# A change to a kernel

A Trainium2 kernel in raw Bass. Each change is traced through the code before it is run; then its result is given, and at the end why.

## The inputs

The reference program's inputs, by name, type and shape:

~~~text
L0_attn_a_hidden_states: float32 [8, 512, 128]
L0_attn_a_q_w: float32 [128, 128]
L0_attn_a_k_w: float32 [128, 128]
L0_attn_a_v_w: float32 [128, 128]
L0_attn_a_b_w: float32 [4, 128]
L0_attn_a_q_cw: float32 [128, 4]
L0_attn_a_k_cw: float32 [128, 4]
L0_attn_a_v_cw: float32 [128, 4]
L0_attn_a_fir_short_w: float32 [4, 32, 5]
L0_attn_a_fir_long_w: float32 [4, 32, 64]
L0_attn_a_mlp1_w: float32 [128, 144]
L0_attn_a_mlp1_b: float32 [128]
L0_attn_a_mlp2_w: float32 [4, 128]
L0_attn_a_mlp2_b: float32 [4]
L0_attn_a_logit_temp: float32 [1]
L0_attn_a_conv_res_logit: float32 [4]
L0_attn_a_norm_w: float32 [32]
L0_attn_a_o_w: float32 [128, 128]
L0_attn_b_WQ: float32 [128, 128]
L0_attn_b_WK: float32 [128, 128]
L0_attn_b_WV: float32 [128, 128]
L0_attn_b_WO: float32 [128, 128]
L0_ffn_w_router: float32 [128, 32]
L0_ffn_w_gate: float32 [32, 128, 128]
L0_ffn_w_up: float32 [32, 128, 128]
L0_ffn_w_down: float32 [32, 128, 128]
~~~

## The kernel

This version passes the check below. Parts that the changes do not touch are left out, as marked.

~~~python
from contextlib import ExitStack
import numpy as np
import concourse.bass as bass
from concourse import mybir
F32 = mybir.dt.float32
BF16 = mybir.dt.bfloat16
I32 = mybir.dt.int32
ALU = mybir.AluOpType
ACT = mybir.ActivationFunctionType
AX = mybir.AxisListType
P = 128
B, L, D = 8, 512, 128
T = B * L
NT = T // P
TB = L // P
H, DK = 4, 32
C = 32
G = T // C
GB = L // C
TAPS = 4
PROB_FLOOR = 0.02
KL = 64
LN_EPS = 1e-5
RING = 4
class Jobs:
    def __init__(self):
        self.n = 0
        self.named = {}
    def next(self, *name):
        i = self.n
        self.n += 1
        if name:
            self.named[name] = i
        return i
    def done(self, *name):
        return self.named[name] + 1
def rows(dram, cols):
    return dram.rearrange("(t p) d -> p t d", p=P)
def attn_a(nc, sems, s_x, x_in, x_out, w, cst):
    NTR = 8
    ctx = ExitStack()
    with ctx:
        R = ctx.enter_context(nc.sbuf_tensor("a_regions", [P, 11, 4096], F32))
        xnT = ctx.enter_context(nc.sbuf_tensor("a_xnT", [P, B, L + TAPS - 1], F32))
        def reg(i, n=1):
            return R[:, i:i + n, :].rearrange("p a b -> p (a b)")
        small = lambda name, shape, dt=F32: ctx.enter_context(nc.sbuf_tensor("a_" + name, shape, dt))
        ident = small("ident", [P, P])
# ... lines 49 to 55 left out
        masks = small("masks", [P, 3, C])
        wbig = small("wbig", [P, 3, P])
        hdr = small("hdr", [P, 16])
        X = reg(9).rearrange("p (t d) -> p t d", t=NT)
        xn = reg(10).rearrange("p (t d) -> p t d", t=NT)
        stats6 = reg(6)[:, 0:NT * 6].rearrange("p (t s) -> p t s", s=6)
        WC = reg(8)[:, 0:12 * P].rearrange("p (s j c) -> p s j c", s=3, j=TAPS)
        CWB = reg(7)[:, 12 * P:24 * P].rearrange("p (s j c) -> p s j c", s=3, j=TAPS)
        WQKV = reg(7)[:, 24 * P:27 * P].rearrange("p (s c) -> p s c", s=3)
        bwT = reg(7)[:, 27 * P:27 * P + H]
        VT = reg(3)
        VH = reg(4).rearrange("p (g d) -> p g d", d=DK)
        vE = reg(5).rearrange("p (t c) -> p t c", c=P)
        vO = reg(6).rearrange("p (t c) -> p t c", c=P)
        FT = reg(1, 2).rearrange("p (r t c) -> p r t c", r=2, t=NT)
        TR = reg(9, 2).rearrange("p (r c f m) -> p r c f m", r=NTR, c=8, f=2)
        LS = reg(9).rearrange("p (g d) -> p g d", d=DK)
        LLG = reg(10).rearrange("p (g d) -> p g d", d=DK)
        KQ = reg(1, 2).rearrange("p (g s c) -> p g s c", s=2, c=C)
        VK = reg(5, 2).rearrange("p (g s c) -> p g s c", s=2, c=C)
        AK = reg(7, 2).rearrange("p (g s c) -> p g s c", s=2, c=C)
        MS = reg(3).rearrange("p (g c) -> p g c", c=C)
        ME = reg(0).rearrange("p (h r c) -> p h r c", h=H, r=C)
        TI = reg(3).rearrange("p (r h c) -> p h r c", h=H, r=C)
        TIr = reg(3).rearrange("p (r n) -> p r n", r=C)
        TMP = reg(5).rearrange("p (h n) -> p h n", h=H)
        TT = reg(0).rearrange("p (g c) -> p g c", c=C)
        AT = reg(3).rearrange("p (g c) -> p g c", c=C)
        SS = reg(0).rearrange("p (g c) -> p g c", c=C)
        DH = reg(3).rearrange("p (g c) -> p g c", c=C)
        QKH = reg(6).rearrange("p (i s g c) -> p i s g c", i=4, s=2, c=C)
        w1s = small("w1s", [P, H, P])
        w2p = small("w2p", [P, DK])
        NW = 8 + 3 + 2 * H + 1 + H
        XS = [LS, LLG, DH, VH]
        SQX = [AK[:, :, 1, :], VK[:, :, 1, :], AK[:, :, 1, :], AK[:, :, 1, :]]
        ST = KQ[:, :, 0, :]
        STT = VK[:, :, 1, :]
        H1 = [reg(0)[:, i * L:(i + 1) * L] for i in range(8)]
        LG = reg(2).rearrange("p (g s) -> p g s", s=DK)
        OH = reg(1).rearrange("p (g d) -> p g d", d=DK)
        O2 = reg(7).rearrange("p (g d) -> p g d", d=DK)
        OSQ = LLG
        OT = reg(9)
        OSCR = reg(7)[:, 3584:4096]
        groups = ((0, 4), (4, 6), (6, 8))
        XR = xnT[:, :, :].rearrange("p b l -> p (b l)")[:, 0:T].rearrange("p (t d) -> p t d", d=D)
# ... lines 103 to 105 left out
        PR = sm[:, 0:512].rearrange("p (g k) -> p g k", k=4)
        R1, R2 = sm[:, 512:512 + G], sm[:, 640:640 + G]
        O3 = sm[:, 1024:1536].rearrange("p (g d) -> p g d", d=DK)
        w1x, bw, flip = (wbig[:, i, :] for i in range(3))
        banks_a = [ctx.enter_context(nc.psum_tensor(f"a_pa{i}", [P, 512], F32)) for i in range(RING)]
        banks_v = [ctx.enter_context(nc.psum_tensor(f"a_pv{i}", [P, 512], F32)) for i in range(RING)]
        sem = lambda name: sems.enter_context(nc.semaphore("a_" + name))
        pe_a, pe_v = sem("pe_a"), sem("pe_v")
        act_job, dve_job = sem("act_job"), sem("dve_job")
        s_w, s_out = sem("s_w"), sem("s_out")
        s_t = [sem(f"s_t{i}") for i in range(NTR)]
        s_pad, s_bw, s_wc, s_ln, s_sd, s_rs = (sem(n) for n in ("pad", "bw", "wc", "ln", "sd", "rs"))
        s_vo, s_voz, s_sq, s_nrm, s_kh, s_dve, s_pool, s_beta, s_vk, s_msb, s_el, s_elp, s_tz = (
            sem(n) for n in ("vo", "voz", "sq", "nrm", "kh", "dve", "pool", "beta", "vk", "msb", "el", "elp", "tz"))
        s_beta0, s_beta1, s_scan, s_kt, s_ss, s_rd, s_bk, s_r2 = (sem(n) for n in ("beta0", "beta1", "scan", "kt", "ss", "rd", "bk", "r2"))
        s_st, s_sqx, s_l2, s_stt, s_hdr2, s_e, s_ex, s_mix, s_ms, s_rms, s_o, s_oT, s_w1s, s_elim, s_bst, s_p, s_pl, s_o2 = (
            sem(n) for n in ("st", "sqx", "l2", "stt", "hdr2", "e", "ex", "mix", "ms", "rms", "o", "oT", "w1s", "elim", "bst", "p", "pl", "o2"))
        JA, JV = Jobs(), Jobs()
        NSLAB = P // 8
        block = ctx.enter_context(nc.Block())
        def eliminate(eng, hs, chain, last):
            n = hs.stop - hs.start
            eng.wait_ge(act_job, JA.done("me", C // 4 - 1))
            eng.wait_ge(s_tz, 1)
            for j in range(C - 1):
                r, c = C - 1 - j, j + 1
                tmp = TMP[:, hs, 0:r * c].rearrange("p h (r c) -> p h r c", c=c)
                if j:
                    eng.wait_ge(chain, 2 * j)
                eng.tensor_tensor(tmp, ME[:, hs, j + 1:C, j:j + 1].to_broadcast([P, n, r, c]),
                                  TI[:, hs, j:j + 1, 0:c].to_broadcast([P, n, r, c]), ALU.mult).then_inc(chain, 1)
                eng.wait_ge(chain, 2 * j + 1)
                ins = eng.tensor_tensor(TI[:, hs, j + 1:C, 0:c], TI[:, hs, j + 1:C, 0:c], tmp, ALU.add)
                if j < C - 2:
                    ins.then_inc(chain, 1)
            ins.then_inc(last, 1)
        def gate_pe(pe, bank_a, bank_v):
            def logits(b):
                bank = bank_v("lg", b)
                pe.wait_ge(act_job, JA.done("h1", b, H - 1))
                for h in range(H):
                    mm = pe.matmul(bank[DK * h:DK * h + DK, :], w2p[:, :], H1[(b * H + h) % 8], start=True, stop=True)
                mm.then_inc(pe_v, 1)
            for b in range(B):
                for h in range(H):
# ... lines 151 to 153 left out
                    pe.matmul(bank[:, :], w1x, xnT[:, b, TAPS - 1:], start=True, stop=False)
                    pe.matmul(bank[:, :], w1s[:, h, :], STT[:, b * GB:(b + 1) * GB, :], start=False, stop=True).then_inc(pe_a, 1)
                if b:
                    logits(b - 1)
            logits(B - 1)
            for b in range(B):
                bank = bank_v("o", b)
                pe.wait_ge(s_oT, b + 1)
                for j in range(TB):
                    t = b * TB + j
                    mm = pe.matmul(bank[:, j * P:(j + 1) * P], OT[:, t * P:(t + 1) * P], wo[:, :], start=True, stop=True)
                mm.then_inc(pe_v, 1)
        def gate_act(act, bank, copy):
            act.wait_ge(act_job, JA.done("ku", B - 1))
            act.wait_ge(pe_a, JA.done("ku", B - 1))
# ... lines 169 to 189 left out
            def exps(n):
                b0, b1 = groups[n]
                gs = slice(b0 * GB, b1 * GB)
                act.wait_ge(s_e, n + 1)
                act.activation(PR[:, gs, :], PR[:, gs, :], ACT.Exp, scale=hdr[:, 10:11]).then_inc(s_ex, 1)
            def squares(n):
                b0, b1 = groups[n]
                for b in range(b0, b1):
                    gs = slice(b * GB, b * GB + GB)
                    act.wait_ge(s_mix, b + 1)
                    act.activation(OSQ[:, gs, :], OH[:, gs, :], ACT.Square).then_inc(s_o, 1)
                act.wait_ge(s_ms, n + 1)
                act.activation(R1[:, b0 * GB:b1 * GB], R1[:, b0 * GB:b1 * GB], ACT.Sqrt, bias=eps[:, 0:1], scale=1.0 / DK).then_inc(s_rms, 1)
# ... lines 203 to 215 left out
        def gate_pool(pool):
            pool.wait_ge(dve_job, JV.done("scan", GB - 2))
            pool.memset(ST[:, :, 16:], 0.0).then_inc(s_bst, 1)
            for b in range(B):
# ... lines 220 to 225 left out
                pool.tensor_tensor(O2[:, gs, :], XS[1][:, gs, :], PR[:, gs, 1:2].to_broadcast([P, GB, DK]), ALU.mult).then_inc(s_pl, 1)
                pool.tensor_tensor(O3, XS[3][:, gs, :], PR[:, gs, 3:4].to_broadcast([P, GB, DK]), ALU.mult).then_inc(s_pl, 1)
                pool.wait_ge(s_pl, 2 * b + 2)
                pool.tensor_tensor(O2[:, gs, :], O2[:, gs, :], O3, ALU.add).then_inc(s_o2, 1)
        @block.tensor
        def _(pe):
            def bank_a(*name):
                i = JA.next(*name)
                if i >= RING:
                    pe.wait_ge(act_job, i - RING + 1)
                return banks_a[i % RING]
            def bank_v(*name):
                i = JV.next(*name)
                if i >= RING:
                    pe.wait_ge(dve_job, i - RING + 1)
                return banks_v[i % RING]
            pe.wait_ge(s_w, 16 * NW)
            for b in range(B):
                bank = bank_a("xnT", b)
                for j in range(TB):
                    pe.wait_ge(s_ln, b * TB + j + 1)
                    mm = pe.transpose(bank[:, j * P:(j + 1) * P], xn[:, b * TB + j, :], ident[:, :])
                mm.then_inc(pe_a, 1)
            pe.wait_ge(s_wc, 2)
            pe.wait_ge(s_pad, 3)
            for b in range(B):
                bank = bank_a("v", b)
                pe.wait_ge(act_job, JA.done("xnT", b))
                for j in range(TAPS):
                    mm = pe.matmul(bank[:, :], WC[:, 2, j, :], xnT[:, b, j:j + L], start=j == 0, stop=j == TAPS - 1)
                mm.then_inc(pe_a, 1)
            pe.wait_ge(s_bw, 1)
            for b in range(B):
                bank = bank_v("beta", b)
                pe.matmul(bank[:, :], bw, xnT[:, b, TAPS - 1:], start=True, stop=True).then_inc(pe_v, 1)
            for b in range(B):
                bank = bank_a("vE", b)
                pe.wait_ge(act_job, JA.done("v", b))
                for j in range(TB):
                    t = b * TB + j
                    mm = pe.transpose(bank[:, j * P:(j + 1) * P], VT[:, t * P:(t + 1) * P], ident[:, :])
                mm.then_inc(pe_a, 1)
            pe.wait_ge(s_voz, 1)
            pe.wait_ge(s_vo, 32)
            for s in range(NSLAB):
                bank = bank_a("fir", s)
                pe.wait_ge(s_t[s % NTR], 16 * (s // NTR + 1))
                for c in range(8):
                    for half in range(2):
                        mm = pe.matmul(bank[:, (2 * c + half) * NT:(2 * c + half + 1) * NT],
                                       TR[:, s % NTR, c, :, :].rearrange("p f m -> p (f m)"), (vO, vE)[half][:, :, 8 * s + c],
                                       start=True, stop=True)
                mm.then_inc(pe_a, 1)
            pe.wait_ge(act_job, JA.done("fir", NSLAB - 1))
            for k in range(2 * B):
                bank = bank_v("firT", k)
                for j in range(4):
                    mm = pe.transpose(bank[:, j * P:(j + 1) * P], FT[:, j % 2, 2 * k + j // 2, :], flip)
                mm.then_inc(pe_v, 1)
            for b in range(B):
                for s in range(2):
                    bank = bank_a("kq", s, b)
                    for j in range(TAPS):
                        mm = pe.matmul(bank[:, :], WC[:, 1 - s, j, :], xnT[:, b, j:j + L], start=j == 0, stop=j == TAPS - 1)
                    mm.then_inc(pe_a, 1)
            for q in range(G // 8):
                bank = bank_v("kk", q)
                pe.wait_ge(act_job, JA.done("kq", 1, q // 2))
                for g in range(8 * q, 8 * q + 8):
                    for h in range(H):
                        e = slice(DK * h, DK * h + DK)
                        mm = pe.matmul(bank[e, (g % 8) * 64:(g % 8) * 64 + 64], KQ[e, g, 0, :],
                                       KQ[e, g, :, :].rearrange("p s c -> p (s c)"), start=True, stop=True)
                mm.then_inc(pe_v, 1)
            pe.wait_ge(s_msb, B)
            for q in range(C // 4):
# ... lines 302 to 340 left out
            for i in range(1, GB - 1):
# ... lines 342 to 346 left out
                for b in range(B):
                    for h in range(H):
                        e = slice(DK * h, DK * h + DK)
                        mm = pe.matmul(bank[e, b * C:(b + 1) * C], AT[e, b * GB + i, :], SS[e, b * GB + i, :],
                                       start=True, stop=True)
                mm.then_inc(pe_v, 1)
            pe.wait_ge(dve_job, JV.done("scan", GB - 2))
            for b in range(B):
                bank = bank_v("dh", b)
                for i in range(GB):
                    g = b * GB + i
                    for h in range(H):
# ... lines 359 to 362 left out
                        mm = pe.matmul(o, AK[e, g, 0, :], VK[e, g, 0, :], start=i == 0, stop=True)
                mm.then_inc(pe_v, 1)
            gate_pe(pe, bank_a, bank_v)
        @block.sync
        def _(sp):
            xr = rows(x_in, D)
            for i in range(B):
                sp.dma_start(X[:, i * TB:(i + 1) * TB, :], xr[:, i * TB:(i + 1) * TB, :]).then_inc(s_x[i], 16)
            sp.dma_start(ident[:, :], cst["ident"]).then_inc(s_w, 16)
            sp.dma_start(flip, cst["flip"]).then_inc(s_w, 16)
            sp.dma_start(masks[:, :, :], cst["masks"]).then_inc(s_w, 16)
            sp.dma_start(WQKV, w["qkvT"]).then_inc(s_w, 16)
            sp.dma_start(CWB.rearrange("p s j c -> p (s j c)"),
                         bass.AP(tensor=w["cw"].tensor, offset=0, ap=[[0, P], [1, 12 * P]])).then_inc(s_w, 16)
            sp.dma_start(bwT, w["bT"]).then_inc(s_w, 16)
            sp.dma_start(w1x, w["w1xT"]).then_inc(s_w, 16)
            sp.dma_start(wo[:, :], w["oT"]).then_inc(s_w, 16)
            sp.dma_start(w2p[:, 0:4], w["w2T"]).then_inc(s_w, 16)
            sp.dma_start(hdr[:, 0:4], bass.AP(tensor=w["b2"].tensor, offset=0, ap=[[0, P], [1, 4]])).then_inc(s_w, 16)
            sp.dma_start(hdr[:, 4:5], bass.AP(tensor=w["temp"].tensor, offset=0, ap=[[0, P], [1, 1]])).then_inc(s_w, 16)
            for h in range(H):
                e = slice(DK * h, DK * h + DK)
                sp.dma_start(hdr[e, 5:6], bass.AP(tensor=w["res"].tensor, offset=h, ap=[[0, DK], [1, 1]])).then_inc(s_w, 16)
                sp.dma_start(hdr[e, 6:7], w["norm"]).then_inc(s_w, 16)
            sp.dma_start(hdr[:, 7:8], w["b1"]).then_inc(s_w, 16)
            sp.wait_ge(s_w1s, 1)
            for h in range(H):
                sp.dma_start(w1s[DK * h:DK * h + 16, h, :], w["w1sT"]).then_inc(s_w, 16)
            for s in range(NSLAB):
                if s == 0:
                    sp.wait_ge(s_ln, NT)
                elif s == NTR // 2:
                    sp.wait_ge(pe_a, JA.done("xnT", B - 1))
                elif s >= NTR:
                    sp.wait_ge(pe_a, JA.done("fir", s - NTR))
                src = bass.AP(tensor=w["fir"].tensor, offset=8 * s * 2 * 192,
                              ap=[[1, P], [192, 16], [1, 64]])
                sp.dma_start(TR[:, s % NTR, :, :, :].rearrange("p c f m -> p (c f) m"), src).then_inc(s_t[s % NTR], 16)
            sp.wait_ge(pe_v, JV.done("lg", B - 1))
            for b in range(B):
                sp.dma_start(XR[:, b * TB:(b + 1) * TB, :], xr[:, b * TB:(b + 1) * TB, :]).then_inc(s_x[b], 16)
            xo = rows(x_out, D)
            for b in range(B):
                sp.wait_ge(dve_job, JV.done("o", b))
# ... lines 407 to 409 left out
        def _(pool):
# ... lines 411 to 414 left out
            pool.memset(w1s[:, :, :], 0.0).then_inc(s_w1s, 1)
            pool.memset(xnT[:, :, 0:TAPS - 1], 0.0).then_inc(s_pad, 2)
            pool.wait_ge(s_w, 16 * NW)
            for s in range(3):
                for j in range(TAPS):
                    ins = pool.tensor_tensor(WC[:, s, j, :], WQKV[:, s, :], CWB[:, s, j, :], ALU.mult)
            ins.then_inc(s_wc, 2)
            pool.wait_ge(s_sd, 1)
            pool.memset(vO[0:64, :, :].rearrange("p (b j) c -> p b j c", j=TB)[:, :, 0, :], 0.0).then_inc(s_voz, 1)
            pool.wait_ge(act_job, JA.done("vE", B - 1))
            pool.dma_start(vO[64:128, :, :], vE[0:64, :, :]).then_inc(s_vo, 16)
            pool.dma_start(vO[0:64, :, :].rearrange("p (b j) c -> p b j c", j=TB)[:, :, 1:, :],
                           vE[64:128, :, :].rearrange("p (b j) c -> p b j c", j=TB)[:, :, 0:TB - 1, :]).then_inc(s_vo, 16)
            pool.wait_ge(s_bk, 1)
            for b in range(B):
                gs = slice(b * GB, b * GB + GB)
                pool.wait_ge(dve_job, JV.done("kk", 2 * b + 1))
                pool.tensor_tensor(MS[:, gs, :], MS[:, gs, :], bk[:, 1, gs].to_broadcast([P, GB, C]),
                                   ALU.mult).then_inc(s_msb, 1)
# ... lines 434 to 444 left out
        def _(act):
            jobs = Jobs()
            def bank(name, *rest):
                i = jobs.next()
                assert JA.named[(name, *rest)] == i, (name, rest)
                act.wait_ge(pe_a, i + 1)
                return banks_a[i % RING]
            def copy(out, in_):
                return act.activation(out, in_, ACT.Copy)
            act.wait_ge(s_pad, 3)
            act.wait_ge(s_sd, 1)
            act.activation(rstd[:, :], mv[:, :, 1], ACT.Sqrt, bias=eps[:, 0:1]).then_inc(s_rs, 1)
            for b in range(B):
                copy(xnT[:, b, TAPS - 1:], bank("xnT", b)[:, :]).then_inc(act_job, 1)
            for b in range(B):
                act.activation(VT[:, b * L:(b + 1) * L], bank("v", b)[:, :], ACT.Silu).then_inc(act_job, 1)
            for b in range(B):
                copy(vE[:, b * TB:(b + 1) * TB, :].rearrange("p t c -> p (t c)"), bank("vE", b)[:, :]).then_inc(act_job, 1)
            for s in range(NSLAB):
                src = bank("fir", s)[:, :].rearrange("p (c r t) -> p c r t", c=8, r=2)
                for half in range(2):
                    ins = copy(FT[:, half, :, 8 * s:8 * s + 8].rearrange("p t c -> p c t"), src[:, :, half, :])
                ins.then_inc(act_job, 1)
            act.wait_ge(s_beta0, 1)
            act.activation(beta[:, :], beta[:, :], ACT.Sigmoid).then_inc(s_beta1, 1)
            act.wait_ge(pe_v, JV.done("firT", 2 * B - 1))
            for b in range(B + 1):
                if b < B:
                    for s in range(2):
                        act.activation(KQ[:, b * GB:(b + 1) * GB, s, :],
                                       bank("kq", s, b)[:, :].rearrange("p (g c) -> p g c", c=C), ACT.Silu).then_inc(act_job, 1)
                if b:
# ... lines 477 to 486 left out
            def ku(b):
                copy(KQ[:, b * GB:(b + 1) * GB, 0, :], bank("ku", b)[:, :].rearrange("p (g c) -> p g c", c=C)).then_inc(act_job, 1)
            for q in range(G // 8):
                copy(VK[:, 8 * q:8 * q + 8, :, :].rearrange("p g s c -> p (g s c)"), bank("uw", q)[:, :]).then_inc(act_job, 1)
            for b in range(B):
                ku(b)
            gate_act(act, bank, copy)
        @block.vector
        def _(dve):
            jobs = Jobs()
            link_n = [0]
            def link(ins):
                link_n[0] += 1
                ins.then_inc(s_dve, 1)
                dve.wait_ge(s_dve, link_n[0])
            def bank(name, *rest):
                i = jobs.next()
                assert JV.named[(name, *rest)] == i, (name, rest)
                dve.wait_ge(pe_v, i + 1)
                return banks_v[i % RING]
            bc = lambda ap, n=GB: ap.to_broadcast([P, n, C])
# ... lines 508 to 517 left out
            for t in range(NT):
                dve.tensor_scalar(xn[:, t, :], X[:, t, :], mv[:, t, 0:1], rstd[:, t:t + 1], ALU.subtract, ALU.mult).then_inc(s_ln, 1)
            dve.wait_ge(s_w, 16 * NW)
            dve.tensor_copy(bw.rearrange("p (h r) -> p h r", h=H), bwT.to_broadcast([P, H, DK])).then_inc(s_bw, 1)
            for b in range(B):
                if b:
# ... lines 524 to 527 left out
            dve.tensor_copy(beta[:, :], beta[:, :]).then_inc(s_beta0, 1)
            for b in range(B):
                dve.wait_ge(act_job, JA.done("v", b))
                dve.transpose(VH[:, b * GB:(b + 1) * GB, :].rearrange("p g d -> p (g d)"), VT[:, b * L:(b + 1) * L])
            dve.wait_ge(s_beta1, 1)
            dve.tensor_scalar(beta[:, :], beta[:, :], 1e-6, None, ALU.max).then_inc(s_beta, 1)
            for k in range(2 * B):
                src = bank("firT", k)[:, :].rearrange("p (r f m) -> p r f m", r=4, f=2)
                for f in range(2):
                    ins = dve.transpose((LLG, LS)[f][:, 8 * k:8 * k + 8, :].rearrange("p (r i) d -> p r (i d)", i=2), src[:, :, f, :])
                ins.then_inc(dve_job, 1)
            for b in range(B + 1):
                gs = slice(b * GB, b * GB + GB)
                if b < B:
                    dve.wait_ge(act_job, JA.done("kq", 1, b))
                    if b >= 4:
                        dve.wait_ge(s_rd, b - 3)
# ... lines 545 to 561 left out
            for q in range(G // 8):
                gs = slice(8 * q, 8 * q + 8)
                kk = bank("kk", q)[:, :].rearrange("p (g s c) -> p g s c", g=8, s=2)
                dve.tensor_tensor(MS[:, gs, :], kk[:, :, 0, :], masks[:, 0:1, :].to_broadcast([P, 8, C]), ALU.mult)
                dve.tensor_tensor(AK[:, gs, 0, :], kk[:, :, 1, :], masks[:, 1:2, :].to_broadcast([P, 8, C]), ALU.mult).then_inc(dve_job, 1)
            dve.wait_ge(pe_a, JA.done("me", C // 4 - 1))
            link(dve.memset(reg(3), 0.0))
# ... lines 569 to 572 left out
            for q in range(G // 8):
                gs = slice(8 * q, 8 * q + 8)
                qa = bank("qa", q)[:, :].rearrange("p (g s c) -> p g s c", g=8, s=2)
                dve.tensor_tensor(KQ[:, gs, 1, :], KQ[:, gs, 1, :], qa[:, :, 0, :], ALU.subtract)
                dve.tensor_tensor(AT[:, gs, :], masks[:, 2:3, :].to_broadcast([P, 8, C]), qa[:, :, 1, :], ALU.subtract).then_inc(dve_job, 1)
                if q == 0:
                    dve.wait_ge(dve_job, JV.done("kk", G // 8 - 1))
# ... lines 580 to 678 left out
E_ = 32
F = 128
CAP = -(-T * 5 // (4 * E_))
SLOTS = E_ * CAP
CH = 4
CT = CH * CAP // P
def moe(nc, sems, s_x, x0, x_in, x_out, w, cst, xbuf, ybuf, tag, first):
    ctx = ExitStack()
    with ctx:
        sb = lambda name, shape, dt=F32: ctx.enter_context(nc.sbuf_tensor(f"{tag}_{name}", shape, dt))
        sem = lambda name: sems.enter_context(nc.semaphore(f"{tag}_{name}"))
        X, XT = sb("X", [P, NT, D]), sb("XT", [P, NT, D])
        tr = sb("tr", [P, SLOTS])
        wg, wu, wd = (sb(n, [P, E_, F]) for n in ("wg", "wu", "wd"))
        BR = sb("BR", [P, SLOTS // P, D])
        YA, YB = sb("YA", [P, E_, D]), sb("YB", [CAP - P, E_, D])
        GY = BR[:, 0:NT, :]
        wr, ident, eps = sb("wr", [P, E_]), sb("ident", [P, P]), sb("eps", [P, 1])
# ... lines 697 to 700 left out
        LG, EX = sb("LG", [P, NT, E_]), sb("EX", [P, NT, E_])
        OH, PO = sb("OH", [P, NT, E_], BF16), sb("PO", [P, NT, E_], BF16)
# ... lines 703 to 707 left out
        banks_a = [ctx.enter_context(nc.psum_tensor(f"{tag}_pa{i}", [P, 512], F32)) for i in range(RING)]
        banks_v = [ctx.enter_context(nc.psum_tensor(f"{tag}_pv{i}", [P, 512], F32)) for i in range(RING)]
        pe_a, pe_v, act_job, dve_job = (sem(n) for n in ("pe_a", "pe_v", "act_job", "dve_job"))
        s_gy = [sem(f"gy{b}") for b in range(B)]
        s_c, s_w, s_z, s_zf, s_sd, s_rs, s_ln, s_dve, s_bf, s_lg, s_ex, s_oh, s_idx, s_sc, s_sg, s_y, s_xs, s_out = (
            sem(n) for n in ("c", "w", "z", "zf", "sd", "rs", "ln", "dve", "bf", "lg", "ex", "oh", "idx", "sc", "sg", "y", "xs", "out"))
        JA, JV = Jobs(), Jobs()
# ... lines 715 to 717 left out
            def bank_a(*name):
                i = JA.next(*name)
                if i >= RING:
                    pe.wait_ge(act_job, i - RING + 1)
                return banks_a[i % RING]
            def bank_v(*name):
                i = JV.next(*name)
                if i >= RING:
                    pe.wait_ge(dve_job, i - RING + 1)
                return banks_v[i % RING]
# ... lines 728 to 749 left out
            def down(e):
                if e % 2 == 0:
                    down.bank = bank_a("y", e // 2)
                o = (e % 2) * 2 * D
                pe.wait_ge(dve_job, JV.done("gu", e))
                pe.matmul(down.bank[:, o:o + D], hT[:, e % 4, 0:P], wd[:, e, :], start=True, stop=True)
                mm = pe.matmul(down.bank[0:CAP - P, o + D:o + 2 * D], hT[:, e % 4, P:CAP], wd[:, e, :], start=True, stop=True)
                if e % 2:
                    mm.then_inc(pe_a, 1)
            def turn(c):
                pe.wait_ge(s_x[c], x0 + 32)
                for k in range(0, CT, 4):
                    bank = bank_a("bt", c, k)
                    for j in range(k, min(k + 4, CT)):
                        mm = pe.transpose(bank[:, (j - k) * P:(j - k + 1) * P], BR[:, CT * c + j, :], ident[:, :])
                    mm.then_inc(pe_a, 1)
# ... lines 766 to 828 left out
            def bank(name, *rest):
                i = jobs.next()
                assert JA.named[(name, *rest)] == i, (name, rest)
                act.wait_ge(pe_a, i + 1)
                return banks_a[i % RING]
            def copy(out, in_):
                return act.activation(out, in_, ACT.Copy)
# ... lines 836 to 842 left out
            def turn(c):
                for k in range(0, CT, 4):
                    n = min(4, CT - k) * P
                    if c == 0 and k == 0:
                        act.wait_ge(pe_v, JV.done("lg", 1))
                    copy(tr[:, (c * CT + k) * P:(c * CT + k) * P + n], bank("bt", c, k)[:, 0:n]).then_inc(act_job, 1)
            def y(q):
                src = bank("y", q)[:, :].rearrange("p (e s d) -> p e s d", e=2, s=2)
                copy(YA[:, 2 * q:2 * q + 2, :], src[:, :, 0, :])
                copy(YB[:, 2 * q:2 * q + 2, :], src[0:CAP - P, :, 1, :]).then_inc(act_job, 1)
# ... lines 853 to 867 left out
            def link(ins):
                link_n[0] += 1
                ins.then_inc(s_dve, 1)
                dve.wait_ge(s_dve, link_n[0])
            def bank(name, *rest):
                i = jobs.next()
                assert JV.named[(name, *rest)] == i, (name, rest)
                dve.wait_ge(pe_v, i + 1)
                return banks_v[i % RING]
# ... lines 877 to 941 left out
HB, DB = 16, D // 16
CLAMP = 1e5
Q_PART = (0, 0, 1, 1, 0, 2)
K_PART = (0, 1, 0, 1, 2, 0)
NTERM = len(Q_PART)
MAXROW = NTERM * DB
SEC = (0, 512, 896, 1152)
PW = 1280
def attn_b(nc, sems, s_x, x0, x_in, x_out, w, cst, stack):
    ctx = ExitStack()
    with ctx:
        sb = lambda name, shape, dt=F32: ctx.enter_context(nc.sbuf_tensor(f"b_{name}", shape, dt))
        sem = lambda name: sems.enter_context(nc.semaphore(f"b_{name}"))
        X = sb("X", [P, NT, D])
        xn, xnT = sb("xn", [P, 2 * TB, D]), sb("xnT", [P, 2, L])
        wp = sb("wp", [P, 5, D])
        rope = sb("rope", [P, 4, L])
        WO = sb("WO", [P, D])
        ident, eps = sb("ident", [P, P]), sb("eps", [P, 1])
        identb, mqf, mq, mk = sb("identb", [P, P], BF16), sb("mqf", [P, 2, P]), sb("mq", [P, P], BF16), sb("mk", [P, P], BF16)
        mv, stats6, rstd = sb("mv", [P, NT, 2]), sb("stats6", [P, NT, 6]), sb("rstd", [P, NT])
        RT = sb("RT", [P, 2, 2, L])
        PS = sb("PS", [P, 2, 2, 3, L], BF16)
        QS, KS = sb("QS", [P, 2, HB, L], BF16), sb("KS", [P, 2, HB, L], BF16)
        zr = sb("zr", [3, L], BF16)
        VX = sb("VX", [P, 3, TB, HB, 32])
        PB = sb("PB", [P, 8, PW])
        MX, MR = sb("MX", [P, TB, HB]), sb("MR", [P, TB, HB])
        N3 = sb("N3", [P, TB, 3, HB], BF16)
        NMT = sb("NMT", [3 * HB, L], BF16)
        OT, RC, OTK, OTT = sb("OT", [P, 2, L]), sb("RC", [P, TB, 4]), sb("OTK", [P, TB, D]), sb("OTT", [P, L])
        banks_a = [ctx.enter_context(nc.psum_tensor(f"b_pa{i}", [P, 512], F32)) for i in range(RING)]
        banks_v = [ctx.enter_context(nc.psum_tensor(f"b_pv{i}", [P, 512], F32)) for i in range(RING)]
        pe_a, pe_v, act_job, dve_job = (sem(n) for n in ("pe_a", "pe_v", "act_job", "dve_job"))
        (s_c, s_set, s_cb, s_sd, s_rs, s_ln, s_dve, s_pool, s_ps, s_nm, s_cp, s_cd, s_qz, s_vx, s_out) = (
            sem(n) for n in ("c", "set", "cb", "sd", "rs", "ln", "dve", "pool", "ps", "nm", "cp", "cd", "qz", "vx", "out"))
# ... lines 978 to 980 left out
        JA, JV = Jobs(), Jobs()
        NC = 5
        LOADS = 16 * (2 * NTERM + 1)
# ... lines 984 to 1007 left out
        def load(sp, b):
            s = b % 2
            sp.wait_ge(s_st[s], 32 * (b // 2 + 1))
            sp.wait_ge(s_set, 3)
            sp.wait_ge(s_qz, 1)
            if b >= 2:
                sp.wait_ge(pe_a, JA.done("sc", b - 2, HB - 1, 2))
            for t in range(NTERM):
                e = slice(DB * t, DB * t + DB)
                for k, (S, part) in enumerate(((QS, Q_PART), (KS, K_PART))):
                    sp.dma_start(S[e, s, :, :], stack[s, k, part[t]].rearrange("(h d) t -> d h t", d=DB)).then_inc(s_ld[s], 16)
            sp.dma_start(QS[MAXROW:MAXROW + 3, s, :, :], zr[:, None, :].to_broadcast([3, HB, L])).then_inc(s_ld[s], 16)
# ... lines 1020 to 1022 left out
            def bank_a(*name):
                i = JA.next(*name)
                if i >= RING:
                    pe.wait_ge(act_job, i - RING + 1)
                return banks_a[i % RING]
            def bank_v(*name):
                i = JV.next(*name)
                if i >= RING:
                    pe.wait_ge(dve_job, i - RING + 1)
                return banks_v[i % RING]
# ... lines 1033 to 1153 left out
            def link(ins):
                link_n[0] += 1
                ins.then_inc(s_pool, 1)
                pool.wait_ge(s_pool, link_n[0])
            def clamp(n):
                b, h = n // HB, n % HB
                pool.wait_ge(act_job, JA.done("sc", b, h, 0))
                e = PB[:, h % 8, 0:512]
                pool.tensor_scalar(e, e, 1.0, None, ALU.min).then_inc(s_cp, 1)
# ... lines 1163 to 1182 left out
            def bank(name, *rest):
                i = jobs.next()
                assert JA.named[(name, *rest)] == i, (name, rest)
                act.wait_ge(pe_a, i + 1)
                return banks_a[i % RING]
            def copy(out, in_):
                return act.activation(out, in_, ACT.Copy)
# ... lines 1190 to 1223 left out
        def _(dve):
            jobs = Jobs()
            link_n = [0]
            def link(ins):
                link_n[0] += 1
                ins.then_inc(s_dve, 1)
                dve.wait_ge(s_dve, link_n[0])
            def bank(name, *rest):
                i = jobs.next()
                assert JV.named[(name, *rest)] == i, (name, rest)
                dve.wait_ge(pe_v, i + 1)
                return banks_v[i % RING]
            def clamp(n):
                b, h = n // HB, n % HB
                dve.wait_ge(act_job, JA.done("sc", b, h, 2))
                e = PB[:, h % 8, 512:PW]
                dve.tensor_scalar(e, e, 1.0, None, ALU.min).then_inc(s_cd, 1)
# ... lines 1241 to 1252 left out
            for step, b, i in steps():
# ... lines 1254 to 1283 left out
                elif step == "norm":
# ... lines 1285 to 1290 left out
                    dve.tensor_tensor(OTK[:, :, 4 * DB * i:4 * DB * (i + 1)].rearrange("p t (j d) -> p t j d", j=4),
                                      src[:, :, :, 0:DB], RC[:, :, :].to_broadcast([P, TB, 4, DB]), ALU.mult).then_inc(dve_job, 1)
                elif step == "out":
                    xb = X[:, b * TB:(b + 1) * TB, :].rearrange("p t d -> p (t d)")
                    dve.tensor_tensor(xb, xb, bank("out", b)[:, :], ALU.add).then_inc(dve_job, 1)
def layers(nc, x_in, x_out, wa, wb, wf, ca, cb, cf):
    x1, x2, x3 = (nc.dram_tensor(f"x{i}", [T, D], F32).ap() for i in (1, 2, 3))
    xbuf = nc.dram_tensor("xbuf", [SLOTS + T, D], F32).ap()
    ybuf = nc.dram_tensor("ybuf", [SLOTS + 1, D], F32).ap()
    stack = nc.dram_tensor("stack", [2, 2, 3, P, L], BF16).ap()
    with ExitStack() as sems:
        s_x = [sems.enter_context(nc.semaphore(f"batch{b}")) for b in range(B)]
        attn_a(nc, sems, s_x, x_in, x1, wa, ca)
        moe(nc, sems, s_x, 32, x1, x2, wf, cf, xbuf, ybuf, "f1", True)
        attn_b(nc, sems, s_x, 64, x2, x3, wb, cb, stack)
        moe(nc, sems, s_x, 80, x3, x_out, wf, cf, xbuf, ybuf, "f2", False)
def kernel(**inputs):
    import concourse.bacc as _bacc
    from concourse.bass_utils import run_bass_kernel_spmd as _run
    x = np.ascontiguousarray(inputs["L0_attn_a_hidden_states"]).reshape(T, D)
    a = {n[len("L0_attn_a_"):]: np.asarray(v) for n, v in inputs.items() if n.startswith("L0_attn_a_")}
    b = {n[len("L0_attn_b_"):]: np.asarray(v) for n, v in inputs.items() if n.startswith("L0_attn_b_")}
    f = {n[len("L0_ffn_w_"):]: np.asarray(v) for n, v in inputs.items() if n.startswith("L0_ffn_w_")}
    fir = np.zeros((P, 2, 3 * KL), np.float32)
    fir[:, 0, KL:2 * KL] = a["fir_long_w"].reshape(P, KL)
    fir[:, 1, 2 * KL - 5:2 * KL] = a["fir_short_w"].reshape(P, 5)
    swap = np.arange(D) ^ 1
    weights = {
        "a": {"qkvT": np.stack([a["q_w"].T, a["k_w"].T, a["v_w"].T], axis=1),
              "cw": np.stack([a["q_cw"].T, a["k_cw"].T, a["v_cw"].T]),
              "bT": a["b_w"].T, "w1xT": a["mlp1_w"][:, :D].T, "w1sT": a["mlp1_w"][:, D:].T,
              "oT": a["o_w"].T, "fir": fir, "w2T": a["mlp2_w"].T, "b2": a["mlp2_b"],
# ... lines 1323 to 1330 left out
    turns = np.float32(10000.0) ** -(((p % DB) // 2).astype(np.float32) / np.float32(DB // 2))
    angle = np.arange(L, dtype=np.float32)[None] * turns
    cos, sin = np.cos(angle), np.sin(angle) * np.where(p % 2 == 0, -1.0, 1.0)
    later = np.where(q > p, -1e30, 0.0)
    ident = p == q
    constants = {
        "a": {"ident": ident, "flip": q == 64 * (p // 64) + 63 - p % 64,
              "masks": np.stack([-1.0 * (r > c), 1.0 * (c >= r), 1.0 * (c == r)], axis=1)},
        "b": {"ident": ident, "causal": np.stack([later, later.T], axis=1),
              "rope": np.stack([cos / np.sqrt(DB), sin / np.sqrt(DB), cos, sin], axis=1)},
        "f": {"ident": ident, "tri": p <= q, "rank": np.tile(np.arange(E_, 0, -1), (P, 1)),
              "dump": SLOTS + p + P * np.arange(NT)[None]},
    }
    nc = _bacc.Bacc("TRN2", target_bir_lowering=False, num_devices=1)
    arrays = {}
    def given(name, array):
        arrays[name] = np.ascontiguousarray(array)
        return nc.dram_tensor(name, array.shape, mybir.dt.from_np(array.dtype), kind="ExternalInput").ap()
# ... lines 1349 to 1351 left out
    out = nc.dram_tensor("out_0_dram", (T, D), F32, kind="ExternalOutput").ap()
# ... lines 1353 to 1356 left out
~~~

## The check

Each version is built for the chip and then run in the instruction-level simulator with its race detector on. The run must end, and the outputs must be finite and agree with the reference within bounds. A version can fail by a data race, a semaphore race, a deadlock, NaN or inf, wrong values, a read of memory that it has not written, or a refusal by the build. The simulator fills memory that was never written with NaN and refuses most reads of bytes that still belong to an earlier tile.

## Change 1, to the kernel above

~~~diff
--- before.py
+++ after.py
@@ -37,7 +37,7 @@
 def rows(dram, cols):
     return dram.rearrange("(t p) d -> p t d", p=P)
 def attn_a(nc, sems, s_x, x_in, x_out, w, cst):
-    NTR = 8
+    NTR = 4
     ctx = ExitStack()
     with ctx:
         R = ctx.enter_context(nc.sbuf_tensor("a_regions", [P, 11, 4096], F32))
@@ -65,10 +65,10 @@
         bwT = reg(7)[:, 27 * P:27 * P + H]
         VT = reg(3)
         VH = reg(4).rearrange("p (g d) -> p g d", d=DK)
+        v0 = reg(9).rearrange("p (t c) -> p t c", c=P)
         vE = reg(5).rearrange("p (t c) -> p t c", c=P)
         vO = reg(6).rearrange("p (t c) -> p t c", c=P)
-        FT = reg(1, 2).rearrange("p (r t c) -> p r t c", r=2, t=NT)
-        TR = reg(9, 2).rearrange("p (r c f m) -> p r c f m", r=NTR, c=8, f=2)
+        TR = reg(1, 2).rearrange("p (r h d n) -> p r h d n", r=NTR, h=H, d=4)
         LS = reg(9).rearrange("p (g d) -> p g d", d=DK)
         LLG = reg(10).rearrange("p (g d) -> p g d", d=DK)
         KQ = reg(1, 2).rearrange("p (g s c) -> p g s c", s=2, c=C)
@@ -121,7 +121,7 @@
         s_st, s_sqx, s_l2, s_stt, s_hdr2, s_e, s_ex, s_mix, s_ms, s_rms, s_o, s_oT, s_w1s, s_elim, s_bst, s_p, s_pl, s_o2 = (
             sem(n) for n in ("st", "sqx", "l2", "stt", "hdr2", "e", "ex", "mix", "ms", "rms", "o", "oT", "w1s", "elim", "bst", "p", "pl", "o2"))
         JA, JV = Jobs(), Jobs()
-        NSLAB = P // 8
+        NSLAB = DK // 4
         block = ctx.enter_context(nc.Block())
         def eliminate(eng, hs, chain, last):
             n = hs.stop - hs.start
@@ -265,23 +265,23 @@
                     t = b * TB + j
                     mm = pe.transpose(bank[:, j * P:(j + 1) * P], VT[:, t * P:(t + 1) * P], ident[:, :])
                 mm.then_inc(pe_a, 1)
+            for b in range(B):
+                bank = bank_a("vR", b)
+                pe.wait_ge(act_job, JA.done("vE", b))
+                pe.matmul(bank[:, :], flip, v0[:, b * TB:(b + 1) * TB, :].rearrange("p t c -> p (t c)"),
+                          start=True, stop=True).then_inc(pe_a, 1)
             pe.wait_ge(s_voz, 1)
             pe.wait_ge(s_vo, 32)
             for s in range(NSLAB):
-                bank = bank_a("fir", s)
                 pe.wait_ge(s_t[s % NTR], 16 * (s // NTR + 1))
-                for c in range(8):
-                    for half in range(2):
-                        mm = pe.matmul(bank[:, (2 * c + half) * NT:(2 * c + half + 1) * NT],
-                                       TR[:, s % NTR, c, :, :].rearrange("p f m -> p (f m)"), (vO, vE)[half][:, :, 8 * s + c],
-                                       start=True, stop=True)
-                mm.then_inc(pe_a, 1)
-            pe.wait_ge(act_job, JA.done("fir", NSLAB - 1))
-            for k in range(2 * B):
-                bank = bank_v("firT", k)
-                for j in range(4):
-                    mm = pe.transpose(bank[:, j * P:(j + 1) * P], FT[:, j % 2, 2 * k + j // 2, :], flip)
-                mm.then_inc(pe_v, 1)
+                for half in range(2):
+                    bank = bank_v("fir", s, half)
+                    for d in range(4):
+                        for h in range(H):
+                            mm = pe.matmul(bank[DK * h:DK * h + DK, d * P:(d + 1) * P],
+                                           (vO, vE)[half][:, :, DK * h + 4 * s + d], TR[:, s % NTR, h, d, :],
+                                           start=True, stop=True)
+                    mm.then_inc(pe_v, 1)
             for b in range(B):
                 for s in range(2):
                     bank = bank_a("kq", s, b)
@@ -389,15 +389,11 @@
             for h in range(H):
                 sp.dma_start(w1s[DK * h:DK * h + 16, h, :], w["w1sT"]).then_inc(s_w, 16)
             for s in range(NSLAB):
-                if s == 0:
-                    sp.wait_ge(s_ln, NT)
-                elif s == NTR // 2:
-                    sp.wait_ge(pe_a, JA.done("xnT", B - 1))
-                elif s >= NTR:
-                    sp.wait_ge(pe_a, JA.done("fir", s - NTR))
-                src = bass.AP(tensor=w["fir"].tensor, offset=8 * s * 2 * 192,
-                              ap=[[1, P], [192, 16], [1, 64]])
-                sp.dma_start(TR[:, s % NTR, :, :, :].rearrange("p c f m -> p (c f) m"), src).then_inc(s_t[s % NTR], 16)
+                if s >= NTR:
+                    sp.wait_ge(pe_v, JV.done("fir", s - NTR, 1))
+                src = bass.AP(tensor=w["fir"].tensor, offset=16 * s * 2 * 3 * KL,
+                              ap=[[1, P], [3 * KL, 2 * 4 * H], [1, KL]])
+                sp.dma_start(TR[:, s % NTR].rearrange("p h d (f m) -> p (h d f) m", f=2), src).then_inc(s_t[s % NTR], 16)
             sp.wait_ge(pe_v, JV.done("lg", B - 1))
             for b in range(B):
                 sp.dma_start(XR[:, b * TB:(b + 1) * TB, :], xr[:, b * TB:(b + 1) * TB, :]).then_inc(s_x[b], 16)
@@ -420,11 +416,11 @@
                     ins = pool.tensor_tensor(WC[:, s, j, :], WQKV[:, s, :], CWB[:, s, j, :], ALU.mult)
             ins.then_inc(s_wc, 2)
             pool.wait_ge(s_sd, 1)
-            pool.memset(vO[0:64, :, :].rearrange("p (b j) c -> p b j c", j=TB)[:, :, 0, :], 0.0).then_inc(s_voz, 1)
-            pool.wait_ge(act_job, JA.done("vE", B - 1))
-            pool.dma_start(vO[64:128, :, :], vE[0:64, :, :]).then_inc(s_vo, 16)
-            pool.dma_start(vO[0:64, :, :].rearrange("p (b j) c -> p b j c", j=TB)[:, :, 1:, :],
-                           vE[64:128, :, :].rearrange("p (b j) c -> p b j c", j=TB)[:, :, 0:TB - 1, :]).then_inc(s_vo, 16)
+            pool.memset(vO[64:128, :, :].rearrange("p (b j) c -> p b j c", j=TB)[:, :, 0, :], 0.0).then_inc(s_voz, 1)
+            pool.wait_ge(act_job, JA.done("vR", B - 1))
+            pool.dma_start(vO[0:64, :, :], vE[64:128, :, :]).then_inc(s_vo, 16)
+            pool.dma_start(vO[64:128, :, :].rearrange("p (b j) c -> p b j c", j=TB)[:, :, 1:, :],
+                           vE[0:64, :, :].rearrange("p (b j) c -> p b j c", j=TB)[:, :, 0:TB - 1, :]).then_inc(s_vo, 16)
             pool.wait_ge(s_bk, 1)
             for b in range(B):
                 gs = slice(b * GB, b * GB + GB)
@@ -458,16 +454,13 @@
                 copy(xnT[:, b, TAPS - 1:], bank("xnT", b)[:, :]).then_inc(act_job, 1)
             for b in range(B):
                 act.activation(VT[:, b * L:(b + 1) * L], bank("v", b)[:, :], ACT.Silu).then_inc(act_job, 1)
-            for b in range(B):
-                copy(vE[:, b * TB:(b + 1) * TB, :].rearrange("p t c -> p (t c)"), bank("vE", b)[:, :]).then_inc(act_job, 1)
-            for s in range(NSLAB):
-                src = bank("fir", s)[:, :].rearrange("p (c r t) -> p c r t", c=8, r=2)
-                for half in range(2):
-                    ins = copy(FT[:, half, :, 8 * s:8 * s + 8].rearrange("p t c -> p c t"), src[:, :, half, :])
-                ins.then_inc(act_job, 1)
+            act.wait_ge(s_ln, NT)
+            for name, dst in (("vE", v0), ("vR", vE)):
+                for b in range(B):
+                    copy(dst[:, b * TB:(b + 1) * TB, :].rearrange("p t c -> p (t c)"), bank(name, b)[:, :]).then_inc(act_job, 1)
             act.wait_ge(s_beta0, 1)
             act.activation(beta[:, :], beta[:, :], ACT.Sigmoid).then_inc(s_beta1, 1)
-            act.wait_ge(pe_v, JV.done("firT", 2 * B - 1))
+            act.wait_ge(pe_v, JV.done("fir", NSLAB - 1, 1))
             for b in range(B + 1):
                 if b < B:
                     for s in range(2):
@@ -531,11 +524,14 @@
                 dve.transpose(VH[:, b * GB:(b + 1) * GB, :].rearrange("p g d -> p (g d)"), VT[:, b * L:(b + 1) * L])
             dve.wait_ge(s_beta1, 1)
             dve.tensor_scalar(beta[:, :], beta[:, :], 1e-6, None, ALU.max).then_inc(s_beta, 1)
-            for k in range(2 * B):
-                src = bank("firT", k)[:, :].rearrange("p (r f m) -> p r f m", r=4, f=2)
-                for f in range(2):
-                    ins = dve.transpose((LLG, LS)[f][:, 8 * k:8 * k + 8, :].rearrange("p (r i) d -> p r (i d)", i=2), src[:, :, f, :])
-                ins.then_inc(dve_job, 1)
+            dve.wait_ge(pe_a, JA.done("vR", B - 1))
+            for s in range(NSLAB):
+                for half in range(2):
+                    src = bank("fir", s, half)[:, :].rearrange("p (d f m) -> p d f m", d=4, f=2)
+                    for f in range(2):
+                        dst = (LLG, LS)[f].rearrange("p (t r i) d -> p r d i t", r=2, i=2)
+                        ins = dve.transpose(dst[:, half, 4 * s:4 * s + 4], src[:, :, f, :])
+                    ins.then_inc(dve_job, 1)
             for b in range(B + 1):
                 gs = slice(b * GB, b * GB + GB)
                 if b < B:
@@ -1311,9 +1307,10 @@
     a = {n[len("L0_attn_a_"):]: np.asarray(v) for n, v in inputs.items() if n.startswith("L0_attn_a_")}
     b = {n[len("L0_attn_b_"):]: np.asarray(v) for n, v in inputs.items() if n.startswith("L0_attn_b_")}
     f = {n[len("L0_ffn_w_"):]: np.asarray(v) for n, v in inputs.items() if n.startswith("L0_ffn_w_")}
-    fir = np.zeros((P, 2, 3 * KL), np.float32)
-    fir[:, 0, KL:2 * KL] = a["fir_long_w"].reshape(P, KL)
-    fir[:, 1, 2 * KL - 5:2 * KL] = a["fir_short_w"].reshape(P, 5)
+    fir = np.zeros((H, DK // 4, 4, 2, 3 * KL), np.float32)
+    fir[..., 0, KL - 1:2 * KL - 1] = a["fir_long_w"].reshape(H, DK // 4, 4, KL)[..., ::-1]
+    fir[..., 1, KL - 1:KL + 4] = a["fir_short_w"].reshape(H, DK // 4, 4, 5)[..., ::-1]
+    fir = fir.transpose(1, 0, 2, 3, 4).reshape(P, 2, 3 * KL)
     swap = np.arange(D) ^ 1
     weights = {
         "a": {"qkvT": np.stack([a["q_w"].T, a["k_w"].T, a["v_w"].T], axis=1),
@@ -1334,8 +1331,7 @@
     later = np.where(q > p, -1e30, 0.0)
     ident = p == q
     constants = {
-        "a": {"ident": ident, "flip": q == 64 * (p // 64) + 63 - p % 64,
-              "masks": np.stack([-1.0 * (r > c), 1.0 * (c >= r), 1.0 * (c == r)], axis=1)},
+        "a": {"ident": ident, "flip": p + q == P - 1, "masks": np.stack([-1.0 * (r > c), 1.0 * (c >= r), 1.0 * (c == r)], axis=1)},
         "b": {"ident": ident, "causal": np.stack([later, later.T], axis=1),
               "rope": np.stack([cos / np.sqrt(DB), sin / np.sqrt(DB), cos, sin], axis=1)},
         "f": {"ident": ident, "tri": p <= q, "rank": np.tile(np.arange(E_, 0, -1), (P, 1)),
~~~

### Trace

1. The hunks, in order.
- `NTR` 8 → 4: four `s_t` semaphores and four `TR` slots.
- New `v0` in `reg(9)`; `FT` removed; `TR` moves from `reg(9, 2)` to `reg(1, 2)`.
- `NSLAB` 16 → 8.
- PE: eight new `"vR"` jobs on `banks_a`; `"fir"` moves to `banks_v` with 16 jobs and swapped operands; `"firT"` and its `act_job` wait removed.
- SP: the waits on `s_ln` and `pe_a` removed; slot reuse waits on `pe_v`; new source pattern.
- Pool: the halves of `vO` swap; the wait names `"vR"`.
- ACT: new wait on `s_ln`; `"vE"` lands in `v0`, `"vR"` in `vE`; `"fir"` copies removed; the wait before `KQ` names `"fir"`.
- DVE: new wait on `pe_a`; transposes from the `"fir"` banks into strided `LLG`, `LS`.
- Host: `fir` reversed, shifted and reordered; `flip` reverses all 128 rows.

2. Shapes and bounds. `reg(1, 2)` holds 8192 floats; 4 slots × 4 × 4 × n gives n = 128 = 2 × 64. One slab moves [128, 32, 64] on both sides. The offsets are 0, 6144, ..., 43008. The last element read is 43008 + 127 + 31·192 + 63 = 49150, inside the 49152 elements of `fir`. No allocation grows.

3. Does the early load of `TR` hit live data? Slabs 0 to 3 are now issued with no wait of their own. The printed names on regions 1 and 2 are `KQ`, `ST`, `OH` and `LG`. The printed first write of `KQ` follows `act.wait_ge(pe_v, JV.done("fir", NSLAB - 1, 1))`, and the others belong to the gate phase. The two removed waits guarded `X` and `xn` in regions 9 and 10, which `TR` has left. Lines 103 to 105, 411 to 414 and 508 to 527 are partly left out; no printed line touches these regions earlier.

4. Slot ring. The `JV` indices are `"beta"` 0 to 7 and `("fir", s, half)` at 8 + 2s + half. For s = 0 PE waits `s_t[0] >= 16`, for s = 3 `s_t[3] >= 16`. For s = 4 SP waits `pe_v >= 10`, raised by the last matmul of slab 0, and PE waits `s_t[0] >= 32`. For s = 7 SP waits `pe_v >= 16` and PE waits `s_t[3] >= 32`. The Trainium skill page "TensorE: Matmul & The Clock Gate" states that matmuls finish in program order, so the increment on the last one covers all earlier reads of the slot. Each semaphore has one DMA in flight, so only that DMA can meet the wait. `KQ` is written after `pe_v >= 24`, when all eight loads have landed and been read.

5. Region 9 now holds `X`, then `v0`, then `LS`. ACT writes `v0` after `act.wait_ge(s_ln, NT)`, the count of all 32 `tensor_scalar` reads of `X`. The `JA` indices are `"vE"` 16 to 23 and `"vR"` 24 to 31. PE reads batch b of `v0` after `act_job >= 17 + b`, the copy that wrote it. DVE writes `LS` after `pe_a >= 32`, the last `"vR"` matmul. The same wait covers `LLG` over `xn`, read by PE jobs 0 to 7.

6. `vE` and `vO`. Pool's DMAs follow `act_job >= 32`, so all of `vE` is written. The first fills `vO[0:64]` for every t; the second fills `vO[64:128]` for j = 1 to 3; the memset fills j = 0 there, behind the unchanged `s_sd` wait for `stats6`. The three writes are disjoint and cover `vO`. PE waits `s_voz >= 1` and `s_vo >= 32`, the full total of both DMAs, which also orders its reads of `vE` behind ACT. The printed write of `VK` over these regions comes later on ACT than the `pe_v >= 24` wait; lines 545 to 561 are left out.

7. Is there a cycle? `"vR"` 0 needs `act_job >= 21` for its bank, met by the `"vE"` copies. DVE needs `s_beta1`, which ACT raises after the `"vR"` copies and `s_beta0`; none of those depends on `"fir"`. Job 8 waits `dve_job >= 5`, job 12 waits `dve_job >= 9`, and job 23 waits `dve_job >= 20`, each met by DVE jobs whose matmuls were issued earlier. `"kq"` job 32 waits `act_job >= 29`. `JV` still holds 16 jobs between `"beta"` and `"kk"`, and the orders asserted in both `bank` helpers match PE's order. Every wait is reachable.

8. PSUM. One job writes partitions 32h to 32h + 31 and columns 128d to 128d + 127, 16 matmuls that fill the bank. All contract over 128 rows, so they differ in column tile only. The Trainium skill page "PSUM — Partial Sum Buffer" allows column tiles to share a bank and states that a first matmul clears bits, not data. Every matmul has `start=True, stop=True`, so nothing accumulates. DVE reads after `pe_v`, and PE reuses the bank after `dve_job`, carried by the second transpose. The stationary operand is fp32 in SBUF, [128, 32] with a step of 128 inside the row.

9. Values. `flip` gives `vE[q, t]` = token 128t + 127 − q. The load gives `TR[p, ..., m]` = `fir[row][p + m]`. For half 1 the output token is 128t + 64 + m, so the lag is p + m − 63, and `fir[63 + l]` = w[63 − l]. In the old code the flipped output was token 127 − m, index 127 − lag, and `fir[127 - l]` = w[63 − l]: the same weight. The short filter gives w[4 − l] in both. For half 0, `vO[p]` = `vE[64 + p]` = token 128t + 63 − p, and `vO[64 + q, t]` = `vE[q, t − 1]` = token 128t − 1 − q, so the lag is again p + m − 63, with zeros at each batch start. Host rows run (s, h, d, f), matching offset `16 * s * 2 * 3 * KL` and channel `DK * h + 4 * s + d`.

10. The DVE transpose. The source is [128, 4, 64] with partition 32h + t. Blocks of 32 × 32 give partition 32h + (m mod 32) and free order (d, i, t). The destination is [128, 4, 2, 32] with steps 1, 32 and 128, 256 elements on each side, at chunk g = 4t + 2·half + i and channel 4s + d. That chunk holds tokens 128t + 64·half + 32i onward, as before. Over s = 0 to 7 and both halves each element of `LLG` and `LS` is written once, so neighbouring transposes interleave without overlapping. All later steps stay inside the partition row. Whether the builder accepts differing dimension splits for this instruction, the Trainium skill does not say.

11. Weighing. No printed line yields a race, a cycle, an unwritten read or a wrong index. The riskiest new access is the DVE write of `LS` over `v0`, closed by `dve.wait_ge(pe_a, JA.done("vR", B - 1))`; next is `v0` over `X`, closed by the `s_ln` wait. The remaining doubt lies in the build's handling of the strided transpose output in step 10 and in the omitted lines of step 3. The forecast is a pass.

Verdict before the run: it passes the check (chance of passing: 66 in 100).

### Result

The version failed with a data race.

~~~text
RaceCondition: Serialization hazard (Pool instruction with Q7 core 4 writing SBUF partitions 64-79 then Pool instruction with Q7 core 0 writing SBUF partitions 64-79): the earlier instruction is Pool instruction #23 and engine Pool is only synchronized with Pool instructions through #9 when the current instruction issues; two Q7 cores both reading, or both writing, the same 16 SBUF partitions at the same time can corrupt data and hang the Pool engine (seen on trn2 hardware). Make the Pool engine wait for the earlier instruction's completion before it issues the current one.
Earlier instruction:
I-4625 :  PL TensorTensor out=[dt.float32@a_regions_set+34176:[[45056, 128], [1, 128]]] in=[dt.float32@a_regions_set+32000:[[45056, 128], [1, 128]], dt.float32@a_regions_set+31616:[[45056, 128], [1, 128]]] op=AluOpType.mult  update:S[a_wc]+=2
Current instruction:
I-4627 :  PL Memset wait:S[a_sd]>=1 out=[dt.float32@a_regions_set+2908160:[[45056, 64], [512, 8], [1, 128]]] mode=Const constant=0  update:S[a_voz]++1
~~~

## Trying a fix

Pool #23 is the last `WC` multiply: offset 34176 is 8·4096 + 11·128, all 128 partitions, update `a_wc` += 2. The current instruction is the `vO` memset: 2908160 = 64·45056 + 6·4096, 64 partitions. Cores are counted from the operand's start partition, so core 4 writes 64-79 in the multiply and core 0 in the memset. The change moved the memset from `vO[0:64]`, where each core kept its own partitions, to `vO[64:128]`. The `s_sd` wait orders only the `stats6` accesses; Pool is synchronized through #9. A repair can make Pool wait for #23, whose completion also puts each core past the earlier multiplies. `s_wc` reaches 2 exactly then. The printed `MS` multiplies afterwards are covered through `s_voz`, PE's `"kk"` jobs and `dve_job`.

~~~diff
--- before.py
+++ after.py
@@ -417,4 +417,5 @@
             ins.then_inc(s_wc, 2)
             pool.wait_ge(s_sd, 1)
+            pool.wait_ge(s_wc, 2)
             pool.memset(vO[64:128, :, :].rearrange("p (b j) c -> p b j c", j=TB)[:, :, 0, :], 0.0).then_inc(s_voz, 1)
             pool.wait_ge(act_job, JA.done("vR", B - 1))
~~~

The memset now issues only after the last `WC` multiply completes on all cores, so no core can share partitions 64-127 with it. The multiply needs only `s_w` and earlier Pool work, so the wait adds no cycle, and no count changes. The later `MS` multiplies are ordered behind the memset through PE and DVE. The doubt left is a second fault hidden behind this one, in the strided transposes or the omitted lines. Chance of passing: 79 in 100.

The patched version passed the check.

The run confirms that Pool's wait for its own last `WC` multiply removes the reported hazard, and that no second fault stops the check; the patched version was not run on a chip. The wait cures the fault and keeps the whole change. It gives up only the overlap of the memset with the tail of the multiplies. No other printed Pool compute instruction of `attn_a` starts away from partition 0.

## Why change 1 failed

The deciding rule comes from the message: two Q7 cores must not both read, or both write, the same 16 partitions at once, even at different bytes. The cores are counted from the operand's first partition, so a new start partition gives the same partitions to other cores.

In the passing kernel the multiplies and the memset both began at partition 0, so each group of partitions stayed on one core, and that core's own order protected the lines. The Trainium skill page "GPSIMD Engine Reference" says that consecutive Pool instructions do not order the cores against each other. The message reports corruption and hangs seen on trn2; a chip was not run.

The trace in hindsight. Step 6 stopped short. It closed the memset with "the memset fills j = 0 there, behind the unchanged `s_sd` wait for `stats6`. The three writes are disjoint and cover `vO`." Those sentences are true, but they check bytes of `vO` and `stats6` only. No step visited the Pool instruction before the memset.

The printed code showed the gap: `ins.then_inc(s_wc, 2)` is followed by `pool.wait_ge(s_sd, 1)` alone, and in the printed lines of `attn_a` only PE waits on `s_wc`. The move from `vO[0:64` to `vO[64:128` called for a question.

Step 11's "No printed line yields a race" is therefore false. The counts in steps 2, 4, 5 and 7 hold on recount. The strided transpose that the trace doubted stands unchanged in the patched version, which passed.

To carry over. When a change moves the start partition of a Pool compute instruction, list the Pool compute instructions before and after it that reach the same partitions from another start partition, even at other bytes. For each pair in which both read, or both write, the same partitions, check that Pool issues the later one behind a wait that follows the completion of the earlier one, through its own semaphore or a chain of waits, or behind an explicit drain. Disjoint addresses do not close this, nor does a wait on another engine's semaphore that does not itself follow that completion.
